# A change to a kernel

A Trainium2 kernel in raw Bass for eight cores. Each change is traced through the code before it is run; then its result is given, and at the end why.

## The inputs

From the reference program:

~~~python
kernel_name = 'mk_recurrent_d1_jaxref_2048_9c1908'
def setup_inputs(seed: int = 0):
    np.random.seed(seed)
    _w = jnp.asarray
    def _L0_attn_setup():
        import jax, jax.numpy as jnp
        import numpy as np
        B, T, FEATS, HEAD = (2, 2048, 2048, 16)
        DIM_HEAD = FEATS // HEAD
        EPS = float(jnp.finfo(jnp.float32).eps)
        def _rms_norm(u, g):
            return u * jax.lax.rsqrt(jnp.mean(u * u, axis=-1, keepdims=True) + EPS) * g
        key = jax.random.key(seed)
        kx, kw = jax.random.split(key)
        x = jax.random.normal(kx, (B, T, FEATS), dtype=jnp.float32)
        W = jax.random.normal(kw, (FEATS, FEATS), dtype=jnp.float32) / np.sqrt(FEATS)
        g1 = jnp.ones((DIM_HEAD,), dtype=jnp.float32)
        g2 = jnp.ones((DIM_HEAD,), dtype=jnp.float32)
        g3 = jnp.ones((DIM_HEAD,), dtype=jnp.float32)
        return {'x': x, 'W': W, 'g1': g1, 'g2': g2, 'g3': g3}
    _L0_attn_in = _L0_attn_setup()
    def _L0_ffn_setup():
        import jax, jax.numpy as jnp
        import numpy as np
        HIDDEN = 2048
        INTER = 8192
        B, S = (4, 1024)
        def _qmatmul(x, w_int8, scale):
            y = jnp.einsum('bsh,ho->bso', x, w_int8.astype(x.dtype))
            return y * scale
        key = jax.random.key(seed)
        ks = jax.random.split(key, 7)
        x = jax.random.normal(ks[0], (B, S, HIDDEN), dtype=jnp.float32)
        w_gate = jax.random.randint(ks[1], (HIDDEN, INTER), -128, 128, dtype=jnp.int32).astype(jnp.int8)
        w_up = jax.random.randint(ks[2], (HIDDEN, INTER), -128, 128, dtype=jnp.int32).astype(jnp.int8)
        w_down = jax.random.randint(ks[3], (INTER, HIDDEN), -128, 128, dtype=jnp.int32).astype(jnp.int8)
        s_gate = jax.random.uniform(ks[4], (INTER,), dtype=jnp.float32) * 0.02 + 0.001
        s_up = jax.random.uniform(ks[5], (INTER,), dtype=jnp.float32) * 0.02 + 0.001
        s_down = jax.random.uniform(ks[6], (HIDDEN,), dtype=jnp.float32) * 0.02 + 0.001
        return {'x': x, 'w_gate': w_gate, 'w_up': w_up, 'w_down': w_down, 's_gate': s_gate, 's_up': s_up, 's_down': s_down}
    _L0_ffn_in = _L0_ffn_setup()
    _d = {
        "L0_attn_x": _L0_attn_in["x"],
        "L0_attn_W": _L0_attn_in["W"],
        "L0_attn_g1": _L0_attn_in["g1"],
        "L0_attn_g2": _L0_attn_in["g2"],
        "L0_attn_g3": _L0_attn_in["g3"],
        "L0_ffn_w_gate": _L0_ffn_in["w_gate"],
        "L0_ffn_w_up": _L0_ffn_in["w_up"],
        "L0_ffn_w_down": _L0_ffn_in["w_down"],
        "L0_ffn_s_gate": _L0_ffn_in["s_gate"],
        "L0_ffn_s_up": _L0_ffn_in["s_up"],
        "L0_ffn_s_down": _L0_ffn_in["s_down"],
    }
    _x0 = _d["L0_attn_x"]
    _d["L0_attn_x"] = jax.random.normal(jax.random.fold_in(jax.random.key(seed), 1), (4, 2048, 2048), dtype=_x0.dtype)
    del _x0
    return _d
~~~

## The kernel

This version passes the check below. Parts that the changes do not touch are left out, as marked.

~~~python
import numpy as np
import ml_dtypes
import concourse.bass as bass
import concourse.mybir as mybir
from concourse.bass_utils import run_bass_kernel_spmd
from contextlib import ExitStack
F32 = mybir.dt.float32
BF16 = mybir.dt.bfloat16
I8 = mybir.dt.int8
AF = mybir.ActivationFunctionType
AX = mybir.AxisListType
ALU = mybir.AluOpType
KB = 1024
NTB = 16
NH = 16
NT = 2048
NC = 2048
ITOT = 8192
SEMAPHORES = (
    "ident_in", "small_in", "consts_set", "gq_set",
    "x_in0", "x_in1", "x_in2", "x_in3", "x_hi0", "x_hi1", "x_hi2", "x_hi3", "xT_in0", "xT_in1",
    "first_in0", "first_in1", "first_in2", "first_gate", "first_up", "first_tanh", "first_gated", "first_fused",
# ... lines 23 to 32 left out
def build():
    nc = bass.Bass("TRN2", target_bir_lowering=False)
    x_in = nc.dram_tensor("x_in", [NT, NC], F32, kind="ExternalInput")
    wt_in = nc.dram_tensor("wt_in", [NC, NC], F32, kind="ExternalInput")
    ws_in = nc.dram_tensor("ws_in", [NC, NC], F32, kind="ExternalInput")
    gs_in = nc.dram_tensor("gs_in", [128, 132], F32, kind="ExternalInput")
    gr_in = nc.dram_tensor("gr_in", [1, 256], F32, kind="ExternalInput")
    wgu_in = nc.dram_tensor("wgu_in", [64, 128, 2, 16, 128], I8, kind="ExternalInput")
    wd_in = nc.dram_tensor("wd_in", [64, 128, 4, 512], I8, kind="ExternalInput")
    sd_in = nc.dram_tensor("sd_in", [1, NC], F32, kind="ExternalInput")
    id_in = nc.dram_tensor("id_in", [128, 128], BF16, kind="ExternalInput")
    out_hbm = nc.dram_tensor("out", [1024, NC], F32, kind="ExternalOutput")
    s_dram = nc.dram_tensor("s_dram", [1024, NC], BF16, kind="Internal")
    base = (nc.sbuf_base + 31) & ~31
    def sb(name, shape, dtype, off):
        return nc.alloc_sbuf_tensor_at(name, shape, dtype, offset=base + off)
# ... lines 49 to 51 left out
    E = sb("E", [128, 24, 1024], BF16, 96 * KB)
    fuse_a = sb("fuse_a", [128, 4, 1024], BF16, 192 * KB)
    fuse_b = sb("fuse_b", [128, 2, 1024], BF16, 202 * KB + 864)
    XS = sb("XS", [128, 2560], BF16, 202 * KB + 864)
# ... lines 56 to 105 left out
    with ExitStack() as ctx:
        PS = ctx.enter_context(nc.psum_tensor("PS", [128, 4096], F32))
        sem = {n: ctx.enter_context(nc.semaphore(n)) for n in SEMAPHORES}
# ... lines 109 to 111 left out
        wt_ld = [ctx.enter_context(nc.semaphore(f"wt_in{i}")) for i in range(8)]
        ws_ld = [ctx.enter_context(nc.semaphore(f"ws_in{i}")) for i in range(16)]
        wgu_ld = [ctx.enter_context(nc.semaphore(f"wgu_in{i}")) for i in range(4)]
        wd_ld = [ctx.enter_context(nc.semaphore(f"wd_in{i}")) for i in range(8)]
        xr_ld = [ctx.enter_context(nc.semaphore(f"xr_in{i}")) for i in range(4)]
        sb_ld = [ctx.enter_context(nc.semaphore(f"sb_in{i}")) for i in range(4)]
        o_st = [ctx.enter_context(nc.semaphore(f"out_st{i}")) for i in range(4)]
# ... lines 119 to 121 left out
        UNITS = ([(tb, q) for q in range(4) for tb in range(4)]
                 + [(tb, q) for tb in range(4, 14) for q in range(4)]
                 + [(14, 0), (14, 1), (15, 0), (15, 1), (14, 2), (14, 3), (15, 2), (15, 3)])
        def unit_bank(i):
            return 512 * ((i + 2) % 6)
        def x_place(tb):
            return tb if tb < 4 else tb % 2
        def x_landed(tb):
            return 16 if tb < 4 else 16 * ((tb - 4) // 2 + 2)
        def last_unit(tb):
            return max(i for i, (tile, q) in enumerate(UNITS) if tile == tb)
        def turn_bank(tb, grp):
            return (2 + 4 * (tb == 1) + grp) % 8
        SLOTS = 24
        def row_block(row):
            return (row + 8) % 16
        def slot_of(s):
            if s < 16:
                return 8 + s // 2, 8 * (s % 2)
            return s - 16, 0
        def column_blocks(s):
            rb, first = slot_of(s)
            if not first:
                return (0, 4)
            return (12, 8) if rb < 12 else (12,)
        def e_slot(h, row):
            return (16 * h + row) % 24
        def first_bank(b, up):
            return 512 * ((6, 0, 4)[b] + up)
        EARLY = 19
        Y_SLOT = (8, 9, 10, 11, 12, 13, 14, 15, 16, 17, 19, 20, 22, 23)
        FILL = (1, 1, 3, 1, 3, 3, 3, 3, 2, 2, 2, 2, 1, 1, 1, 1, 1, 1, 0, 0, 0, 0, 0, 0)
        FILL_0 = (8,) * 2 + (3, 3, 2) * 4 + (2,) * 4 + (1,) * 4 + (2,) * 2
        SUMS = {17: (8, 9, 10, 11), 18: (0, 1), 19: (2,), 20: (3, 4), 21: (5,), 22: (6, 7)}
        def unit_in(h):
            return h + 1
        def U(e):
            return (1, 3, 5)[e] if e < 3 else e + 3
        LATE = EARLY + 3
        def wgu_place(blk):
            return 2 + blk % 2 if blk < 11 else blk % 4
        def wgu_loads(blk):
            return sum(wgu_place(b) == wgu_place(blk) for b in range(blk + 1))
        def fuse_at(blk):
            if blk < 4:
                return fuse_a[:, blk, :]
            if blk < 6:
                return fuse_c[:, blk - 4, :]
            if blk == 10:
                return fuse_e[:, :]
            if blk == 63:
                return fuse_b[:, 0, :]
            return fuse_d[:, {6: 5, 7: 7, 8: 1, 9: 3, 11: 0, 12: 2, 13: 4, 14: 6}.get(blk, blk - 7), :]
        def early_bank(e):
            return 512 * {0: 6, 17: 0}.get(e, 4)
        def late_bank(u):
            return 1024 * ((u - LATE) % 4)
        def down_bank(rt):
            return 512 * ((rt + 4) % 8)
        WS_ORDER = tuple(range(2, 15)) + (1, 15, 0)
        def ws_half(fc, half):
            if fc == 1:
                return fuse_b[:, half, :]
            if 2 <= fc < 7 or fc == 15:
                return rn[:, 2 * min(fc, 7) + half, 1024:2048]
            return ws[fc - 7 if fc else 8][:, 1024 * half:1024 * (half + 1)]
        @block.tensor
        def pe(t):
            t.wait_ge(sem["ident_in"], 16)
            def turn_xn(tb, grp):
                if tb % 2 and grp < 2:
                    t.wait_ge(sem["xn_half"], tb // 2 + 1)
                else:
                    t.wait_ge(sem["xn_set"], tb + 1)
                if tb >= 2:
                    t.wait_ge(sem["xnT_set"], grp + (1 if tb == 2 else 7))
                ofs = 512 * turn_bank(tb, grp)
                for kk in range(4):
# ... lines 200 to 204 left out
                mm.then_inc(sem["xn_turned"], 1)
            def first_matmuls(b, up, half):
                ofs = first_bank(b, up) + 256 * half
                for k in range(16):
                    if b == 0 and up == 0 and k % 4 == 0:
                        grp = k // 4
                        if half == 0 and grp < 2:
                            t.wait_ge(sem["xnT_set"], 5 + grp)
                        elif half == 0:
                            t.wait_ge(sem["xnT_copied"], grp - 1)
                        elif grp < 2:
                            t.wait_ge(sem["xnT_copied"], 3 + grp)
                        else:
                            t.wait_ge(sem["xnT_set"], 9 + grp)
                    mm = t.matmul(PS[:, ofs:ofs + 256], wgu_first[b][:, up, k, :],
                                  xnT_lo[:, k, 256 * half:256 * (half + 1)],
                                  start=(k == 0), stop=(k == 15))
                if half:
                    mm.then_inc(sem["first_up" if up else "first_gate"], 1)
            for tb in range(2):
                for grp in range(4):
# ... lines 226 to 237 left out
            for up in range(2):
                for k in range(16):
                    mm = t.matmul(PS[:, first_bank(2, up):first_bank(2, up) + 512],
                                  wgu_first[2][:, up, k, :], xnT_lo[:, k, 0:512],
                                  start=(k == 0), stop=(k == 15))
                mm.then_inc(sem["first_up" if up else "first_gate"], 1)
            def unit(i, a, b):
                tb, q = UNITS[i]
                if a == 0:
                    if tb >= 4:
                        t.wait_ge(xT_ld[tb % 2], 16 * ((tb - 4) // 2 + 1))
                    if i in (2, 3):
                        t.wait_ge(sem["first_fused"], 3)
                    elif i in (4, 5):
                        t.wait_ge(sem["first_fused"], 2)
                    if i >= 6:
                        t.wait_ge(sem["rn_set"], i - 5)
                pofs = unit_bank(i)
                for k in range(a, b):
                    if tb == 0 and k % 8 == 0:
                        t.wait_ge(wt_ld[2 * q + k // 8], 16)
                    lhsT = (xnT_lo[:, k, 128 * tb:128 * (tb + 1)] if tb < 8
                            else xnT_t[tb % 2][:, k, :])
                    mm = t.matmul(PS[:, pofs:pofs + 512], lhsT,
                                  whT[:, k, 512 * q:512 * (q + 1)],
                                  start=(k == 0), stop=(k == 15))
# ... lines 264 to 272 left out
            def y_matmul(h, m):
                row, n = divmod(m, 2)
                if n == 0:
                    t.wait_ge(sem["z_set"], 16 * h + row + 1)
                if m == 0:
                    t.wait_ge(sem["fbc_set"], h + 1)
                mm = t.matmul(PS[:, 3072 + 512 * n:3584 + 512 * n],
                              rn[:, h, 128 * row_block(row):128 * (row_block(row) + 1)],
                              E[:, e_slot(h, row), 512 * n:512 * (n + 1)],
                              start=(row == 0), stop=(row == 15))
                if m == 31:
                    mm.then_inc(sem["y_done"], 1)
            def early_matmul(e, m):
                blk, half = divmod(U(e), 2)
                up, k = divmod(m, 16)
                pofs = early_bank(e) + 512 * up
                if m == 0:
                    t.wait_ge(wgu_ld[wgu_place(blk)], 16 * wgu_loads(blk))
                    if e == 0:
                        t.wait_ge(sem["first_fused"], 2)
                    elif e == 1:
                        t.wait_ge(sem["rn_set"], 64)
                    elif e <= 16:
                        t.wait_ge(sem["cs_kept"], e - 1)
                        t.wait_ge(sem["cs_copied"], e - 1)
                    elif e == 18:
                        t.wait_ge(sem["cs_kept"], NH)
                        t.wait_ge(sem["cs_copied"], NH)
                elif m == 16:
                    if 2 <= e <= 16:
                        t.wait_ge(sem["frow_set"], e - 1)
                    elif e == 18:
                        t.wait_ge(sem["frow_set"], NH)
                mm = t.matmul(PS[:, pofs:pofs + 512], wgu[wgu_place(blk)][:, up, k, :],
                              xnT_lo[:, k, 512 * half:512 * (half + 1)],
                              start=(k == 0), stop=(k == 15))
                if m == 15:
                    mm.then_inc(sem["early_gate"], 1)
                elif m == 31:
                    mm.then_inc(sem["early_up"], 1)
            def y_row(h, row):
                for n in range(2):
                    y_matmul(h, 2 * row + n)
            def turn_f(h):
                t.wait_ge(sem["f_set"], h + 1)
                t.wait_ge(sem["early_fused"], h + 2)
                t.matmul(PS[0:16, 2560:2688], f_hl[:, :], ident[:, :],
                         start=True, stop=True).then_inc(sem["f_turned"], 1)
            def spread_f(h):
                t.wait_ge(sem["frow_set"], h + 1)
                if h >= 1:
                    t.wait_ge(sem["y_set"], h)
                else:
                    t.wait_ge(sem["sel_set"], 1)
                for jb in range(8):
                    mm = t.matmul(PS[:, 3072 + 128 * jb:3072 + 128 * (jb + 1)], sel[:, jb, :],
                                  frow[:, :], start=True, stop=True)
                mm.then_inc(sem["f_spread"], 1)
            t.wait_ge(sem["consts_set"], 3)
            for h in range(NH):
                t.wait_ge(sem["rnTq_set"], h + 1)
                fill = 0
                for s in range(SLOTS):
                    if h == 0 and s < 2:
                        t.wait_ge(sem["rn_set"], 60 + 2 * s)
                    if SLOTS * h + s >= 2:
# ... lines 339 to 346 left out
                    if h >= 1:
                        if h >= 2 and s < 2:
                            y_row(h - 2, 14 + s)
                        if s == 2:
                            turn_f(h - 1)
                        elif s == 3:
                            spread_f(h - 1)
                        for m in range(fill, fill + FILL[s]):
                            early_matmul(unit_in(h), m)
                        fill += FILL[s]
                        if s in Y_SLOT:
                            y_row(h - 1, Y_SLOT.index(s))
                    else:
                        for m in range(fill, fill + FILL_0[s]):
                            early_matmul(m // 32, m % 32)
                        fill += FILL_0[s]
                    if s == 17:
                        t.wait_ge(sem["early_gated"], unit_in(h) + 1 if h >= 1 else 2)
                    for jb in SUMS.get(s, ()):
                        if jb < 8:
                            parts = [E[:, e_slot(h, row), 128 * jb:128 * (jb + 1)]
                                     for row in range(8)]
                        else:
                            parts = [XS[:, 512 * row + 128 * (jb - 8):512 * row + 128 * (jb - 7)]
                                     for row in range(4)]
                        for i, part in enumerate(parts):
                            mm = t.matmul(PS[:, 2048 + jb:2049 + jb], part, ones_c[:, :],
                                          start=(i == 0), stop=(i == len(parts) - 1))
                        if jb == 7:
                            mm.then_inc(sem["cs_done"], 1)
            y_row(NH - 2, 14)
            y_row(NH - 2, 15)
            t.wait_ge(sem["exp_done"], SLOTS * NH - 1)
            for m in range(32):
                if m == 4:
                    turn_f(NH - 1)
                elif m == 12:
                    spread_f(NH - 1)
                early_matmul(17, m)
            for row in range(2):
                y_row(NH - 1, row)
            t.wait_ge(sem["exp_done"], SLOTS * NH)
            for m in range(32):
                early_matmul(18, m)
                if m % 8 == 7:
                    y_row(NH - 1, 2 + m // 8)
            t.wait_ge(sem["early_fused"], EARLY - 1)
            for tb, part in ([(0, WS_ORDER[:14]), (1, WS_ORDER[:14]), (0, WS_ORDER[14:]),
                              (1, WS_ORDER[14:])] + [(tb, WS_ORDER) for tb in range(2, 8)]):
                pofs = (tb % 2) * 2048
                if tb == 1:
                    t.wait_ge(sem["early_fused"], EARLY)
                    t.wait_ge(sem["y_set"], NH)
                elif tb >= 2:
                    t.wait_ge(sem["s_staged"], tb - 1)
                for fc in part:
                    if tb == 0:
                        if 2 <= fc <= 11:
# ... lines 405 to 407 left out
                    for n in range(4):
                        mm = t.matmul(
                            PS[:, pofs + 512 * n:pofs + 512 * (n + 1)],
                            lhsT, ws_half(fc, n // 2)[:, 512 * (n % 2):512 * (n % 2 + 1)],
                            start=(fc == WS_ORDER[0]), stop=(fc == 0))
                    if fc == 0:
                        mm.then_inc(sem["s_done"], 1)
            for u in range(LATE, 128):
                blk, half = divmod(u, 2)
                pg = late_bank(u)
                w = wgu[wgu_place(blk)]
                if half == 0:
                    t.wait_ge(wgu_ld[wgu_place(blk)], 16 * wgu_loads(blk))
                if u == LATE:
                    t.wait_ge(sem["s_staged"], 7)
                elif u == LATE + 2:
                    t.wait_ge(sem["s_staged"], 8)
                elif u >= LATE + 4:
                    t.wait_ge(sem["fuse_set"], u - LATE - 3)
                for k in range(16):
                    t.matmul(PS[:, pg:pg + 512], w[:, 0, k, :],
                             xnT_lo[:, k, 512 * half:512 * (half + 1)],
                             start=(k == 0), stop=(k == 15))
                for k in range(16):
                    mm = t.matmul(PS[:, pg + 512:pg + 1024], w[:, 1, k, :],
                                  xnT_lo[:, k, 512 * half:512 * (half + 1)],
                                  start=(k == 0), stop=(k == 15))
                mm.then_inc(sem["gu_done"], 1)
            for oc in range(4):
                for q in range(12):
                    grp = 16 * oc + q
                    t.wait_ge(wd_ld[grp % 8], 16 * (grp // 8 + 1))
                    for rt in range(8):
                        if grp == 0:
                            t.wait_ge(sem["fuse_set"], 125 - LATE + rt // 2)
                        elif q == 0:
                            t.wait_ge(sem["dn_scaled"], 8 * (oc - 1) + rt + 1)
                        for u in range(4):
                            mm = t.matmul(PS[:, down_bank(rt):down_bank(rt) + 512],
                                          fuse_at(4 * q + u)[:, 128 * rt:128 * (rt + 1)],
                                          wdb[grp % 8][:, u, :],
                                          start=(q == 0 and u == 0), stop=False)
                        if rt == 7:
                            mm.then_inc(sem["dn_group"], 1)
                for rt in range(8):
                    for q in range(12, 16):
                        grp = 16 * oc + q
                        if rt == 0:
                            t.wait_ge(wd_ld[grp % 8], 16 * (grp // 8 + 1))
                            if grp == 15:
                                t.wait_ge(sem["fuse_set"], 128 - LATE)
                        for u in range(4):
                            mm = t.matmul(PS[:, down_bank(rt):down_bank(rt) + 512],
                                          fuse_at(4 * q + u)[:, 128 * rt:128 * (rt + 1)],
                                          wdb[grp % 8][:, u, :],
                                          start=False, stop=(q == 15 and u == 3))
                        if q == 15:
                            mm.then_inc(sem["dn_done"], 1)
                        elif rt == 7:
                            mm.then_inc(sem["dn_group"], 1)
        @block.vector
        def dve(v):
            def gains():
# ... lines 471 to 489 left out
            def stats(tb):
                for c in range(4):
                    if c == 0:
                        v.wait_ge(x_ld[x_place(tb)], x_landed(tb))
                    elif tb < 4 and c == 2:
                        v.wait_ge(x_hi[tb], 16)
                    v.bn_stats(ln_part[tb % 2][:, c, :],
# ... lines 497 to 504 left out
            def copy_xnT(tb, grp):
                ofs = 512 * turn_bank(tb, grp)
                v.wait_ge(sem["xn_turned"], 4 * tb + grp + 1)
                v.tensor_copy(xnT_lo[:, 4 * grp:4 * (grp + 1), 128 * tb:128 * (tb + 1)],
                              PS[:, ofs:ofs + 512]).then_inc(sem["xnT_set"], 1)
            def first_gate(b):
                ofs = first_bank(b, 0)
                v.wait_ge(sem["first_tanh"], b + 1)
                if b:
                    v.wait_ge(sem["first_fused"], b)
                v.scalar_tensor_tensor(
                    w_sq[1][:, :], w_sq[0][:, :], 1.0, PS[:, ofs:ofs + 512],
                    ALU.add, ALU.mult).then_inc(sem["first_gated"], 1)
            def first_product(b):
                ofs = first_bank(b, 1)
                v.wait_ge(sem["first_gated"], b + 1)
                v.wait_ge(sem["first_up"], b + 1)
                v.scalar_tensor_tensor(
                    fuse_at(b)[:, 0:512], PS[:, ofs:ofs + 512],
                    hgu[:, b:b + 1], w_sq[1][:, :],
                    ALU.mult, ALU.mult).then_inc(sem["first_fused"], 1)
            def sums(i):
                v.wait_ge(sem["w_sq"], i + 1)
                v.reduce_sum(rmsS[i % 2][:, :],
                             bass.AP(w_sq[i % 2], 0, [[512, 128], [128, 4], [1, 128]]),
                             axis=AX.X).then_inc(sem["w_red"], 1)
            def norm(i):
                tb, q = UNITS[i]
                v.wait_ge(sem["w_rs"], 2 * i + 2)
                v.tensor_tensor(
                    bass.AP(rn, 4 * q * 2048 + tb * 128, [[32768, 128], [2048, 4], [1, 128]]),
                    bass.AP(PS, unit_bank(i), [[4096, 128], [128, 4], [1, 128]]),
                    bass.AP(rsv[i % 2], 0, [[8, 128], [1, 4], [0, 128]]),
                    ALU.mult).then_inc(sem["rn_set"], 1)
# ... lines 539 to 554 left out
            def turned_and_scaled(h):
                v.wait_ge(rnT_ld[h % 2], 16 * (h // 2 + 1))
                v.tensor_scalar_mul(rnTq[h % 2][:, :, :], rnT[h % 2][:, :, :],
                                    gv[:, 2:3]).then_inc(sem["rnTq_set"], 1)
            def row_sums(h):
                v.wait_ge(sem["exp_done"], SLOTS * (h + 1))
                v.wait_ge(sem["cs_kept"], h + 1)
                v.wait_ge(sem["cs_copied"], h + 1)
                v.tensor_add(Sc[:, :], S1[h % 2][:, :], S2[h % 2][:, :]).then_inc(sem["s_all"], 1)
                v.wait_ge(sem["s_all"], h + 1)
                v.reciprocal(rS[h % 2][:, :], Sc[:, :]).then_inc(sem["rs_set"], 1)
                v.wait_ge(sem["rs_set"], h + 1)
                if h >= 1:
                    v.wait_ge(sem["f_turned"], h)
                v.tensor_copy(f_hl[:, 0:8], rS[h % 2][:, 0:8]).then_inc(sem["f_high"], 1)
                v.wait_ge(sem["f_high"], h + 1)
                v.tensor_sub(f_hl[:, 8:16], rS[h % 2][:, 0:8],
                             f_hl[:, 0:8]).then_inc(sem["f_set"], 1)
            def rows_of_f(h):
                v.wait_ge(sem["f_turned"], h + 1)
                if h >= 1:
                    v.wait_ge(sem["f_spread"], h)
                v.tensor_copy(frow[:, :], PS[0:16, 2560:2688]).then_inc(sem["frow_set"], 1)
            def keep_f(h):
                v.wait_ge(sem["f_spread"], h + 1)
                if h >= 1:
                    v.wait_ge(sem["z_set"], 16 * h)
                v.tensor_copy(f_bc[:, :], PS[:, 3072:4096]).then_inc(sem["fbc_set"], 1)
            def scale_row(h, row):
                if row == 0:
                    v.wait_ge(sem["fbc_set"], h + 1)
                rb = row_block(row)
                v.scalar_tensor_tensor(
                    E[:, e_slot(h, row), :], f_bc[:, :], rS[h % 2][:, rb:rb + 1],
                    E[:, e_slot(h, row), :], ALU.add, ALU.mult).then_inc(sem["z_set"], 1)
            def result(h):
                v.wait_ge(sem["y_done"], h + 1)
                v.tensor_scalar_mul(rn[:, h, 0:1024], PS[:, 3072:4096],
                                    gv[:, 3:4]).then_inc(sem["y_set"], 1)
            def early_gate(e):
                pofs = early_bank(e)
                v.wait_ge(sem["early_tanh"], e + 1)
                if e >= 1:
                    v.wait_ge(sem["early_fused"], e)
                v.scalar_tensor_tensor(
                    early_g[:, :], early_e[:, :], 1.0, PS[:, pofs:pofs + 512],
                    ALU.add, ALU.mult).then_inc(sem["early_gated"], 1)
            def early_product(e):
                blk, half = divmod(U(e), 2)
                pofs = early_bank(e) + 512
                v.wait_ge(sem["early_gated"], e + 1)
                v.wait_ge(sem["early_up"], e + 1)
                v.scalar_tensor_tensor(
                    fuse_at(blk)[:, 512 * half:512 * (half + 1)], PS[:, pofs:pofs + 512],
                    hgu[:, blk:blk + 1], early_g[:, :],
                    ALU.mult, ALU.mult).then_inc(sem["early_fused"], 1)
            for i in range(64):
                sums(i)
                if i >= 1:
                    norm(i - 1)
                if i % 4 == 3 and 7 <= i < 55:
                    stats((i - 7) // 4 + 4)
                if i == 62:
# ... lines 618 to 622 left out
            for h in range(NH):
                if h >= 1:
# ... lines 625 to 629 left out
                    for row in range(5):
                        scale_row(h - 1, row)
                    early_gate(unit_in(h))
                    for row in range(5, 10):
                        scale_row(h - 1, row)
                else:
                    early_gate(0)
                    early_product(0)
                if h + 1 < NH:
                    if h >= 1:
                        v.wait_ge(sem["att_done"], SLOTS * h)
                    turned_and_scaled(h + 1)
                if h >= 1:
                    for row in range(10, 12):
                        scale_row(h - 1, row)
                    early_product(unit_in(h))
                    for row in range(12, 15):
                        scale_row(h - 1, row)
                else:
                    early_gate(1)
                    early_product(1)
                v.wait_ge(sem["cs_done"], h + 1)
                v.tensor_copy(S2[h % 2][:, 0:8], PS[:, 2048:2056]).then_inc(sem["cs_kept"], 1)
                v.tensor_tensor(S2[h % 2][:, 12:16], PS[:, 2056:2060], S2[h % 2][:, 12:16],
                                ALU.add).then_inc(sem["cs_copied"], 1)
                if h >= 1:
                    scale_row(h - 1, 15)
            row_sums(NH - 1)
            result(NH - 2)
            rows_of_f(NH - 1)
            keep_f(NH - 1)
            for row in range(2):
                scale_row(NH - 1, row)
            for e in (17, 18):
                early_gate(e)
                early_product(e)
                for row in range(6 * (e - 17) + 2, 6 * (e - 16) + 2):
                    scale_row(NH - 1, row)
            for row in range(14, 16):
                scale_row(NH - 1, row)
            result(NH - 1)
            for tb in range(8):
                v.wait_ge(sem["s_done"], tb + 1)
                if tb >= 2:
                    v.wait_ge(s_st[tb % 2], 16 * (tb // 2))
                v.tensor_copy(s_stage[tb % 2][:, :],
                              PS[:, (tb % 2) * 2048:(tb % 2) * 2048 + 2048]).then_inc(sem["s_staged"], 1)
            for u in range(LATE, 128):
                blk, half = divmod(u, 2)
                pu = late_bank(u) + 512
                v.wait_ge(sem["gu_done"], u - LATE + 1)
                v.wait_ge(sem["silu_set"], u - LATE + 1)
                if u == 78:
                    v.wait_ge(s_st[0], 64)
                    v.wait_ge(s_st[1], 64)
                v.scalar_tensor_tensor(
                    fuse_at(blk)[:, 512 * half:512 * (half + 1)], PS[:, pu:pu + 512],
                    suv[:, blk:blk + 1], silu_t[u % 2][:, :],
                    ALU.mult, ALU.mult).then_inc(sem["fuse_set"], 1)
            v.wait_ge(sem["sd_in"], 16)
            def span(i):
                return (0, 512) if i < 31 else (256 * (i - 31), 256 * (i - 30))
            def scale_bank(i):
                oc, rt = divmod(min(i, 31), 8)
                a, b = span(i)
                v.wait_ge(sem["dn_done"], min(i, 31) + 1)
                if i >= 2:
                    v.wait_ge(sem["dn_out"], i - 1)
                v.tensor_tensor(dsc[i % 2][:, a:b], PS[:, down_bank(rt) + a:down_bank(rt) + b],
                                sd_bc[:, 512 * oc + a:512 * oc + b],
                                ALU.mult).then_inc(sem["dn_scaled"], 1)
# ... lines 701 to 714 left out
            for i in range(33):
                if i == 31:
                    scale_bank(32)
                elif i < 30 and i % 8 != 7:
                    scale_bank(i + 1)
                gate_and_add(i)
                if i == 30 or i < 30 and i % 8 == 7:
                    scale_bank(i + 1)
        @block.scalar
        def act(s):
# ... lines 725 to 756 left out
            def root(i):
                s.wait_ge(sem["w_red"], i + 1)
                if i >= 2:
                    s.wait_ge(sem["rn_set"], i - 1)
                s.activation(rsv[i % 2][:, 0:4], rmsS[i % 2][:, :], AF.Ln, bias=eps[:, 1:2],
                             scale=1.0).then_inc(sem["w_rs"], 1)
                s.wait_ge(sem["w_rs"], 2 * i + 1)
                s.activation(rsv[i % 2][:, 0:4], rsv[i % 2][:, 0:4], AF.Exp, bias=0.0,
                             scale=-0.5).then_inc(sem["w_rs"], 1)
            def copy_xnT(tb, grp):
                ofs = 512 * turn_bank(tb, grp)
                s.wait_ge(sem["xn_turned"], 4 * tb + grp + 1)
                s.copy(xnT_lo[:, 4 * grp:4 * (grp + 1), 128 * tb:128 * (tb + 1)],
                       PS[:, ofs:ofs + 512]).then_inc(sem["xnT_copied"], 1)
# ... lines 771 to 786 left out
            for i in range(64):
                pofs = unit_bank(i)
                s.wait_ge(sem["w_done"], i + 1)
                if i >= 2:
                    s.wait_ge(sem["w_red"], i - 1)
                else:
                    s.wait_ge(sem["first_fused"], 3)
                s.activation(w_sq[i % 2][:, :], PS[:, pofs:pofs + 512], AF.Square,
                             bias=0.0, scale=128.0 ** -0.5).then_inc(sem["w_sq"], 1)
                if i >= 1:
                    root(i - 1)
                if i % 4 == 1 and 9 <= i < 57:
                    normalize((i - 9) // 4 + 4)
            s.wait_ge(sem["shift_set"], 2)
            def early_tanh(e):
                blk, pofs = U(e) // 2, early_bank(e)
                s.wait_ge(sem["early_gate"], e + 1)
                if e >= 1:
                    s.wait_ge(sem["early_gated"], e)
                s.activation(early_e[:, :], PS[:, pofs:pofs + 512], AF.Tanh, bias=0.0,
                             scale=hsg[:, blk:blk + 1]).then_inc(sem["early_tanh"], 1)
            for h in range(NH):
                for sl in range(SLOTS):
                    rb, first = slot_of(sl)
                    scores = PS[:, 1024 * (sl % 2):1024 * (sl % 2 + 1)]
                    s.wait_ge(sem["att_done"], SLOTS * h + sl + 1)
                    if first:
                        total = S2[h % 2][:, rb:rb + 1]
                        if h >= 1 and sl == 1:
                            s.wait_ge(sem["cs_done"], h)
                        if rb < 12:
                            dst = XS[:, 512 * (rb - 8):512 * (rb - 8) + 1024]
                        else:
                            scores = PS[:, 1024 * (sl % 2):1024 * (sl % 2) + 512]
                            dst = scores
                    else:
                        dst, total = E[:, e_slot(h, (rb + 8) % 16), :], S1[h % 2][:, rb:rb + 1]
                    s.activation(dst, scores, AF.Exp, bias=shift[:, 1:2], scale=1.0,
                                 accum_out=total).then_inc(sem["exp_done"], 1)
                    if h == 0 and sl == 0:
                        root(63)
                    if h == 0 and sl in (3, 14):
                        early_tanh(sl // 8)
                    elif h >= 1 and sl == 7:
                        early_tanh(unit_in(h))
            for e in range(17, EARLY):
                early_tanh(e)
            for u in range(LATE, 128):
                blk, i = u // 2, u - LATE
                pg = late_bank(u)
                s.wait_ge(sem["gu_done"], i + 1)
                if i >= 2:
                    s.wait_ge(sem["fuse_set"], i - 1)
                s.activation(silu_t[u % 2][:, :], PS[:, pg:pg + 512], AF.Silu,
                             bias=0.0, scale=sgv[:, blk:blk + 1]).then_inc(sem["silu_set"], 1)
            for i in range(33):
                a, b = (0, 512) if i < 31 else (256 * (i - 31), 256 * (i - 30))
                s.wait_ge(sem["dn_scaled"], i + 1)
                if i >= 2:
# ... lines 846 to 849 left out
        def sp_queue(y):
            def load_x(tb):
                y.dma_start(out=x_t[x_place(tb)][:, :],
                            in_=x_in[128 * tb:128 * (tb + 1), :]).then_inc(x_ld[x_place(tb)], 16)
# ... lines 854 to 860 left out
            for tb in range(4, NTB):
# ... lines 862 to 864 left out
                y.dma_start_transpose(
                    out=(xnT_lo[:, :, 128 * tb:128 * (tb + 1)] if tb < 8
                         else xnT_t[tb % 2][:, :, :]),
                    in_=xn_t[tb % 2][:, :]).then_inc(xT_ld[tb % 2], 16)
                if tb + 2 < NTB:
                    load_x(tb + 2)
            y.wait_ge(sem["rn_set"], 59)
            def turn(h):
                y.dma_start_transpose(
                    out=rnT[h % 2][:, :, :], in_=rn[:, h, :]).then_inc(rnT_ld[h % 2], 16)
# ... lines 875 to 884 left out
            y.wait_ge(s_st[1], 64)
            y.wait_ge(sem["gu_done"], 128 - LATE)
            y.dma_start(out=sd_bc[:, :],
                        in_=bass.AP(sd_in, 0, [[0, 128], [1, 2048]])).then_inc(sem["sd_in"], 16)
            def load_x_and_s(i):
                oc, rt = divmod(i, 8)
                y.dma_start(out=xr_t[i % 4][:, :],
                            in_=x_in[128 * rt:128 * (rt + 1),
                                     512 * oc:512 * (oc + 1)]).then_inc(xr_ld[i % 4], 16)
                y.dma_start(out=s_sb[i % 4][:, :],
                            in_=s_dram[128 * rt:128 * (rt + 1),
                                       512 * oc:512 * (oc + 1)]).then_inc(sb_ld[i % 4], 16)
            for i in range(4):
                load_x_and_s(i)
            for i in range(33):
                oc, rt = divmod(min(i, 31), 8)
                a, b = (0, 512) if i < 31 else (256 * (i - 31), 256 * (i - 30))
                y.wait_ge(sem["dn_out"], i + 1)
                y.dma_start(out=out_hbm[128 * rt:128 * (rt + 1), 512 * oc + a:512 * oc + b],
                            in_=outs_t[min(i, 31) % 4][:, a:b]).then_inc(o_st[min(i, 31) % 4], 16)
                if i + 4 < 32:
                    load_x_and_s(i + 4)
            for i in range(4):
                y.wait_ge(o_st[i], 128 if i < 3 else 144)
        @block.gpsimd
        def pool(g):
# ... lines 911 to 922 left out
            for i in range(8):
# ... lines 924 to 926 left out
                g.dma_start(out=whT[:, 8 * kh:8 * kh + 8, 512 * q:512 * (q + 1)],
                            in_=wt_in[1024 * kh:1024 * (kh + 1),
                                      512 * q:512 * (q + 1)].rearrange(
                                "(k p) c -> p k c", k=8)).then_inc(wt_ld[i], 16)
            def load_wgu(blk):
                if blk >= 2:
                    g.wait_ge(wgu_ld[wgu_place(blk)], 16 * (wgu_loads(blk) - 1))
                g.dma_start(out=wgu[wgu_place(blk)][:, :, :, :],
                            in_=wgu_in[blk, :, :, :, :]).then_inc(wgu_ld[wgu_place(blk)], 16)
            def load_ws(fc):
                for half in range(2):
                    g.dma_start(out=ws_half(fc, half),
                                in_=ws_in[128 * fc:128 * (fc + 1),
                                          1024 * half:1024 * (half + 1)]).then_inc(ws_ld[fc], 16)
            g.wait_ge(xT_ld[1], 96)
            load_wgu(0)
            g.wait_ge(sem["att_done"], 1)
            load_wgu(1)
            g.wait_ge(sem["early_up"], 1)
            load_wgu(2)
            for i in range(7):
                g.wait_ge(sem["early_up"], 2 * i + 1 if i else 2)
                load_wgu(i + 3)
                g.wait_ge(sem["y_set"], 2 * i + 2)
                if i >= 2:
                    load_ws(i)
            g.wait_ge(sem["early_up"], 15)
            load_wgu(10)
            g.wait_ge(sem["att_done"], SLOTS * (NH - 1))
            load_ws(7)
            load_ws(9)
            g.wait_ge(sem["early_up"], 17)
            load_wgu(11)
            g.wait_ge(sem["att_done"], SLOTS * NH)
            load_ws(8)
            load_ws(10)
            g.wait_ge(sem["cs_done"], NH)
            load_ws(1)
            g.wait_ge(sem["y_done"], NH - 1)
            for fc in range(11, 15):
                load_ws(fc)
            g.wait_ge(sem["y_done"], NH)
            load_ws(15)
            load_ws(0)
            g.wait_ge(sem["s_done"], 8)
            for blk in range(12, 64):
                if blk >= 15:
                    g.wait_ge(sem["gu_done"], 2 * (blk - 14))
                load_wgu(blk)
            for grp in range(64):
                if grp < 8:
                    g.wait_ge(sem["gu_done"], 2 * (50 + grp // 2))
                else:
                    seen = grp - 7
                    g.wait_ge(sem["dn_group"], seen - seen // 16)
                    if seen % 16 == 0:
                        g.wait_ge(sem["dn_done"], seen // 2)
                    g.wait_ge(wd_ld[grp % 8], 16 * (grp // 8))
                g.dma_start(out=wdb[grp % 8][:, :, :],
                            in_=wd_in[grp, :, :, :]).then_inc(wd_ld[grp % 8], 16)
    return nc
_NC_CACHE = {}
def _get_nc():
    if "nc" not in _NC_CACHE:
        _NC_CACHE["nc"] = build()
    return _NC_CACHE["nc"]
def kernel(L0_attn_x, L0_attn_W, L0_attn_g1, L0_attn_g2, L0_attn_g3,
# ... lines 994 to 996 left out
    W = np.ascontiguousarray(np.asarray(L0_attn_W, dtype=np.float32))
# ... lines 998 to 1037 left out
~~~

## The check

Each version is built for the chip and then run in the instruction-level simulator with its race detector on. The run must end, and the outputs must be finite and agree with the reference within bounds. A version can fail by a data race, a semaphore race, a deadlock, NaN or inf, wrong values, a read of memory that it has not written, or a refusal by the build. The simulator fills memory that was never written with NaN and refuses most reads of bytes that still belong to an earlier tile.

## Change 1, to the kernel above

~~~diff
--- before.py
+++ after.py
@@ -148,13 +148,13 @@
             return (16 * h + row) % 24
         def first_bank(b, up):
             return 512 * ((6, 0, 4)[b] + up)
-        EARLY = 19
+        EARLY = 20
         Y_SLOT = (8, 9, 10, 11, 12, 13, 14, 15, 16, 17, 19, 20, 22, 23)
-        FILL = (1, 1, 3, 1, 3, 3, 3, 3, 2, 2, 2, 2, 1, 1, 1, 1, 1, 1, 0, 0, 0, 0, 0, 0)
-        FILL_0 = (8,) * 2 + (3, 3, 2) * 4 + (2,) * 4 + (1,) * 4 + (2,) * 2
+        FILL = (1, 1, 3, 1, 3, 3, 3, 3, 3, 2, 2, 2, 1, 1, 1, 1, 1, 0, 0, 0, 0, 0, 0, 0)
+        FILL_0 = (8,) * 2 + (4,) * 15 + (3, 2, 3, 3, 2, 3, 4)
         SUMS = {17: (8, 9, 10, 11), 18: (0, 1), 19: (2,), 20: (3, 4), 21: (5,), 22: (6, 7)}
         def unit_in(h):
-            return h + 1
+            return h + 2
         def U(e):
             return (1, 3, 5)[e] if e < 3 else e + 3
         LATE = EARLY + 3
@@ -162,6 +162,10 @@
             return 2 + blk % 2 if blk < 11 else blk % 4
         def wgu_loads(blk):
             return sum(wgu_place(b) == wgu_place(blk) for b in range(blk + 1))
+        def fuse_rows(blk, a, b):
+            if blk == 11 and b <= 512:
+                return XS[:, 2048 + a:2048 + b]
+            return fuse_at(blk)[:, a:b]
         def fuse_at(blk):
             if blk < 4:
                 return fuse_a[:, blk, :]
@@ -173,11 +177,11 @@
                 return fuse_b[:, 0, :]
             return fuse_d[:, {6: 5, 7: 7, 8: 1, 9: 3, 11: 0, 12: 2, 13: 4, 14: 6}.get(blk, blk - 7), :]
         def early_bank(e):
-            return 512 * {0: 6, 17: 0}.get(e, 4)
+            return 512 * {0: 6, 2: 6, 18: 0}.get(e, 4)
         def late_bank(u):
             return 1024 * ((u - LATE) % 4)
         def down_bank(rt):
-            return 512 * ((rt + 4) % 8)
+            return 512 * ((rt + 2 * ((124 - LATE) % 4)) % 8)
         WS_ORDER = tuple(range(2, 15)) + (1, 15, 0)
         def ws_half(fc, half):
             if fc == 1:
@@ -292,16 +296,18 @@
                         t.wait_ge(sem["first_fused"], 2)
                     elif e == 1:
                         t.wait_ge(sem["rn_set"], 64)
-                    elif e <= 16:
-                        t.wait_ge(sem["cs_kept"], e - 1)
-                        t.wait_ge(sem["cs_copied"], e - 1)
-                    elif e == 18:
+                    elif e == 2:
+                        t.wait_ge(sem["early_fused"], 1)
+                    elif e <= 17:
+                        t.wait_ge(sem["cs_kept"], e - 2)
+                        t.wait_ge(sem["cs_copied"], e - 2)
+                    elif e == 19:
                         t.wait_ge(sem["cs_kept"], NH)
                         t.wait_ge(sem["cs_copied"], NH)
                 elif m == 16:
-                    if 2 <= e <= 16:
-                        t.wait_ge(sem["frow_set"], e - 1)
-                    elif e == 18:
+                    if 3 <= e <= 17:
+                        t.wait_ge(sem["frow_set"], e - 2)
+                    elif e == 19:
                         t.wait_ge(sem["frow_set"], NH)
                 mm = t.matmul(PS[:, pofs:pofs + 512], wgu[wgu_place(blk)][:, up, k, :],
                               xnT_lo[:, k, 512 * half:512 * (half + 1)],
@@ -315,7 +321,7 @@
                     y_matmul(h, 2 * row + n)
             def turn_f(h):
                 t.wait_ge(sem["f_set"], h + 1)
-                t.wait_ge(sem["early_fused"], h + 2)
+                t.wait_ge(sem["early_fused"], h + 3)
                 t.matmul(PS[0:16, 2560:2688], f_hl[:, :], ident[:, :],
                          start=True, stop=True).then_inc(sem["f_turned"], 1)
             def spread_f(h):
@@ -382,17 +388,17 @@
                     turn_f(NH - 1)
                 elif m == 12:
                     spread_f(NH - 1)
-                early_matmul(17, m)
+                early_matmul(18, m)
             for row in range(2):
                 y_row(NH - 1, row)
             t.wait_ge(sem["exp_done"], SLOTS * NH)
             for m in range(32):
-                early_matmul(18, m)
+                early_matmul(19, m)
                 if m % 8 == 7:
                     y_row(NH - 1, 2 + m // 8)
             t.wait_ge(sem["early_fused"], EARLY - 1)
-            for tb, part in ([(0, WS_ORDER[:14]), (1, WS_ORDER[:14]), (0, WS_ORDER[14:]),
-                              (1, WS_ORDER[14:])] + [(tb, WS_ORDER) for tb in range(2, 8)]):
+            for tb, part in ([(0, WS_ORDER[:14]), (1, WS_ORDER[:12]), (0, WS_ORDER[14:]),
+                              (1, WS_ORDER[12:])] + [(tb, WS_ORDER) for tb in range(2, 8)]):
                 pofs = (tb % 2) * 2048
                 if tb == 1:
                     t.wait_ge(sem["early_fused"], EARLY)
@@ -444,7 +450,7 @@
                             t.wait_ge(sem["dn_scaled"], 8 * (oc - 1) + rt + 1)
                         for u in range(4):
                             mm = t.matmul(PS[:, down_bank(rt):down_bank(rt) + 512],
-                                          fuse_at(4 * q + u)[:, 128 * rt:128 * (rt + 1)],
+                                          fuse_rows(4 * q + u, 128 * rt, 128 * (rt + 1)),
                                           wdb[grp % 8][:, u, :],
                                           start=(q == 0 and u == 0), stop=False)
                         if rt == 7:
@@ -458,7 +464,7 @@
                                 t.wait_ge(sem["fuse_set"], 128 - LATE)
                         for u in range(4):
                             mm = t.matmul(PS[:, down_bank(rt):down_bank(rt) + 512],
-                                          fuse_at(4 * q + u)[:, 128 * rt:128 * (rt + 1)],
+                                          fuse_rows(4 * q + u, 128 * rt, 128 * (rt + 1)),
                                           wdb[grp % 8][:, u, :],
                                           start=False, stop=(q == 15 and u == 3))
                         if q == 15:
@@ -605,7 +611,7 @@
                 v.wait_ge(sem["early_gated"], e + 1)
                 v.wait_ge(sem["early_up"], e + 1)
                 v.scalar_tensor_tensor(
-                    fuse_at(blk)[:, 512 * half:512 * (half + 1)], PS[:, pofs:pofs + 512],
+                    fuse_rows(blk, 512 * half, 512 * (half + 1)), PS[:, pofs:pofs + 512],
                     hgu[:, blk:blk + 1], early_g[:, :],
                     ALU.mult, ALU.mult).then_inc(sem["early_fused"], 1)
             for i in range(64):
@@ -648,22 +654,25 @@
                 else:
                     early_gate(1)
                     early_product(1)
+                    early_gate(2)
                 v.wait_ge(sem["cs_done"], h + 1)
                 v.tensor_copy(S2[h % 2][:, 0:8], PS[:, 2048:2056]).then_inc(sem["cs_kept"], 1)
                 v.tensor_tensor(S2[h % 2][:, 12:16], PS[:, 2056:2060], S2[h % 2][:, 12:16],
                                 ALU.add).then_inc(sem["cs_copied"], 1)
                 if h >= 1:
                     scale_row(h - 1, 15)
+                else:
+                    early_product(2)
             row_sums(NH - 1)
             result(NH - 2)
             rows_of_f(NH - 1)
             keep_f(NH - 1)
             for row in range(2):
                 scale_row(NH - 1, row)
-            for e in (17, 18):
+            for e in (18, 19):
                 early_gate(e)
                 early_product(e)
-                for row in range(6 * (e - 17) + 2, 6 * (e - 16) + 2):
+                for row in range(6 * (e - 18) + 2, 6 * (e - 17) + 2):
                     scale_row(NH - 1, row)
             for row in range(14, 16):
                 scale_row(NH - 1, row)
@@ -683,7 +692,7 @@
                     v.wait_ge(s_st[0], 64)
                     v.wait_ge(s_st[1], 64)
                 v.scalar_tensor_tensor(
-                    fuse_at(blk)[:, 512 * half:512 * (half + 1)], PS[:, pu:pu + 512],
+                    fuse_rows(blk, 512 * half, 512 * (half + 1)), PS[:, pu:pu + 512],
                     suv[:, blk:blk + 1], silu_t[u % 2][:, :],
                     ALU.mult, ALU.mult).then_inc(sem["fuse_set"], 1)
             v.wait_ge(sem["sd_in"], 16)
@@ -825,11 +834,11 @@
                                  accum_out=total).then_inc(sem["exp_done"], 1)
                     if h == 0 and sl == 0:
                         root(63)
-                    if h == 0 and sl in (3, 14):
+                    if h == 0 and sl in (2, 10, 18):
                         early_tanh(sl // 8)
                     elif h >= 1 and sl == 7:
                         early_tanh(unit_in(h))
-            for e in range(17, EARLY):
+            for e in range(18, EARLY):
                 early_tanh(e)
             for u in range(LATE, 128):
                 blk, i = u // 2, u - LATE
@@ -944,14 +953,18 @@
             load_wgu(1)
             g.wait_ge(sem["early_up"], 1)
             load_wgu(2)
-            for i in range(7):
-                g.wait_ge(sem["early_up"], 2 * i + 1 if i else 2)
+            g.wait_ge(sem["early_up"], 2)
+            load_wgu(3)
+            for i in range(1, 7):
+                g.wait_ge(sem["early_up"], 2 * i + 1)
                 load_wgu(i + 3)
-                g.wait_ge(sem["y_set"], 2 * i + 2)
-                if i >= 2:
-                    load_ws(i)
+                if i >= 3:
+                    g.wait_ge(sem["y_set"], 2 * i)
+                    load_ws(i - 1)
             g.wait_ge(sem["early_up"], 15)
             load_wgu(10)
+            g.wait_ge(sem["y_set"], 14)
+            load_ws(6)
             g.wait_ge(sem["att_done"], SLOTS * (NH - 1))
             load_ws(7)
             load_ws(9)
@@ -971,11 +984,11 @@
             g.wait_ge(sem["s_done"], 8)
             for blk in range(12, 64):
                 if blk >= 15:
-                    g.wait_ge(sem["gu_done"], 2 * (blk - 14))
+                    g.wait_ge(sem["gu_done"], 2 * blk - LATE - 6)
                 load_wgu(blk)
             for grp in range(64):
                 if grp < 8:
-                    g.wait_ge(sem["gu_done"], 2 * (50 + grp // 2))
+                    g.wait_ge(sem["gu_done"], 122 - LATE + 2 * (grp // 2))
                 else:
                     seen = grp - 7
                     g.wait_ge(sem["dn_group"], seen - seen // 16)
~~~

### Trace

1. The hunks in order.
 - EARLY 19→20, so LATE 22→23. FILL and FILL_0 are redistributed, and `unit_in(h)` becomes h+2.
 - `fuse_rows` sends block 11's first half to XS columns 2048–2559.
 - `early_bank`: e=2 moves to bank 6, e=18 to bank 0. `down_bank` depends on LATE.
 - `early_matmul`, `turn_f`: waits shifted by one unit. Tail units become 18 and 19.
 - The S matmul order is split at 12 for tb 1.
 - DVE and ACT gain unit 2 in head 0.
 - Pool: load_ws is moved later, and the `gu_done` thresholds change.

2. Fill counts. FILL: 1+1+3+1=6, then 3×4=12 gives 18, slot 8 gives 3 (21), 2×3 gives 27, five 1s give 32. FILL_0: 16 + 60 = 76, then 3+2+3+3+2+3+4=20, total 96 = 3 units. FILL_0 has 2+15+7=24 entries. Heads 1–15 run units 3–17, and the tail runs 18 and 19: 20 units in all.

3. U(e): e=0,1,2 → 1,3,5 and e=3..19 → 6..22. Halves 0,2,4 come from the first stage. LATE=23 starts at block 11 half 1, and unit 22 (e=19) is block 11 half 0. Every half is produced once.

4. Does LATE odd lose the weight wait? `if half == 0: t.wait_ge(wgu_ld...)` is skipped at u=23, but e=19 waited for block 11 on the same PE queue at m=0. Block 11 is at place 11%4=3. It is overwritten by block 15, which waits for `gu_done` 2·15−23−6=1, the completion of u=23. For block b the previous user is b−4, whose last unit 2b−7 gives count 2b−7−23+1=2b−29. This matches the formula.

5. Places at blocks 12, 13, 14: places 0, 1, 2, loaded after `s_done` 8. Place 2 last held block 10 (10%2=0); e=17 and 18 are units 20, 21. Both precede S on PE, so s_done 8 covers them. Places 0 and 1 are first used at block 12, and their region is hidden; the timing is unchanged.

6. Early loads. Block 2 (unit 5, e=2) goes to place 2 after `early_up` 1: block 0 (also place 2, unit 1 = e 0) is done. Block 3, place 3, waits for `early_up` 2: block 1 (unit 3, e 1) is done. Block 4, place 2, i=1, waits for 3: block 2 done. Block 5 waits for 5: e=3,4 are units 6,7, block 3. Block i+3 waits for 2i+1, matching. Block 10 waits for 15: e=13,14 are units 16,17, block 8, done. Block 11 waits for 17: e=15,16 are units 18,19, block 9, done.

7. Does a Pool wait block PE? Block 4 is needed by e=5 (head 3) and its load waits only for early_up 3 (head 0). Block 5 is needed at e=7 (head 5) and waits for early_up 5 (e=4, head 2). At i=3: early_up 7 (e=6, head 4), block 6 loaded for e=9 (head 7), then y_set 6, ws 2. At i=4: early_up 9 (head 6), block 7 for e=11 (head 9); y_set 6 is head 5's result, available around head 7. At i=6: y_set 10 precedes block 9's load by program order, and block 9 is needed at e=15 (head 13). y_set 12 precedes block 10, needed at e=17 (head 15); result(11) comes in head 13. Block 11 is needed in the tail, after `att_done` 360 and y_set 14; result(13) falls about head 15. No cycle appears.

8. ws targets: `rn[:, 2*min(fc,7)+half, 1024:2048]`. fc=2 writes rn heads 4,5 upper halves and waits for y_set 6, i.e. heads 0–5 finished. fc=5 (heads 10,11) waits at i=6 for y_set 12; fc=6 (12,13) for y_set 14. All match the old y_set 2i+2 for fc=i.

9. Can head 0 wait on itself? e=2, m=0 is at cumulative 64: 16+48 = slot 14. It waits `early_fused` 1. The DVE runs gate 0, product 0, then turned_and_scaled(1), gate 1, product 1, gate 2. Product 0 needs e=0 complete: 32 fills at slot 5. Tanh 0 follows exp slot 2; it needs m=15, done at slot 1. Tanh 1 follows exp 10; e=1's m=15 is index 47, within slot 9 (16+4·8=48). Tanh 2 follows exp 18; e=2's m=15 is index 79, cumulative through slot 16 = 76, slot 17 = 79, slot 18 = 81. So index 79 is issued in slot 18.

10. Is slot 18 of PE blocked by exp 18 not yet complete? The loop's hidden wait concerns the score bank for the slot (two alternating), so slot 18's scores need exp 16. PE issues slot 18's fill after its scores; exp 18 completes, then ACT blocks on early_gate 3, which needs index 79 only. Tanh 2 also waits for early_gated 2.

11. At slot 17, does `if s == 17: t.wait_ge(sem["early_gated"], ... else 2)` cover bank 4 for the sums? Sums write PS[2048:2060], bank 4, where e=1's gate lies. early_gated 2 is gate 1, so bank 4 has been read. Its up bank 5 is not touched by the sums. For h≥1 `unit_in(h)+1` = h+3 counts gates 0..h+2. Tanh 3+ at slot 7: m=15 by cumulative 18 at slot 7, reached.

12. Does head 0's y/f bank conflict with e=2 in banks 6,7? PE's spread_f(0) writes 3072–4095 in head 1, slot 3. `turn_f(0)` first waits `early_fused` 3, so product 2 has read bank 7 and gate 2 bank 6. e=2 overwrites e=0's banks after early_fused 1, product 0. DVE: product 2 waits `early_up` 3, PE head 0 slot 23 (index 95); it precedes head 1's row_sums. No cycle: cs_done 1 needs only PE.

13. e=3 in head 1 uses bank 4, waits cs_kept 1 and cs_copied 1, which DVE issues before product 2. Bank 5 at m=16 waits frow_set 1: turn_f(0) wrote 2560, and it waited early_fused 3, covering e=1. At head 1 slot 2, turn_f is issued before m≥16 (cumulative 16+ is slot 7). For h=2, turn_f(1) waits early_fused 4, e=3. Consistent.

14. Tail: e=18 is in banks 0,1; the PE waited exp_done 383, i.e. slots 0..22 of head 15. Slot 22 even used banks 0,1; done. turn_f(15) at m=4 waits early_fused 18, e=0..17; DVE product 17 occurs in head 15. e=19 in bank 4 waits cs 16, frow_set 16.

15. XS: block 11 half 0 goes to columns 2048–2559 at e=19's product. XS readers are sums in slot 17 and exp writers at `512*(rb-8)` up to 1024 wide; rb=11 reaches 2560. Head 15's sums precede e=19 on PE, and cs_done 16 is waited by DVE before. But XS overlaps fuse_b at the same offset: fuse_b is 4096 bytes, XS columns 0–2047. Columns 2048+ lie outside it, at byte 4096–5119. Does another buffer overlap those bytes later? Lines 56–105 are left out; XS ends at 202K+864+5120 = 207K+864, close to the end, and a later alias is not printed.

16. Why half 0 only: fuse_d slot 0 may alias s_stage or E. Half 1, u=23, writes `fuse_at(11)[512:]` in fuse_d, as before, after result(15) and s staging on DVE. The printed `u == 78` wait on s_st is for other fuse_d or later addresses. Before, unit 22 and 23 of block 11 wrote at this point, so half 1 keeps its time. Half 0 earlier goes only to XS. `fuse_rows(11, 128rt, ...)`: rt 0–3 have b≤512, rt 4–7 read fuse_d 512+. Correct.

17. The S split: tb 0 first 14, tb 1 first 12, tb 0 last two, tb 1 last four. tb 1 waits for early_fused 20 and y_set 16 before banks 4–7. That wait repeats harmlessly. ws weights: ws_ld waits sit under `if tb == 0` in partly hidden lines 405–407; every fc in tb 1's first 12 was waited in tb 0's first 14, and 12, 13 entries likewise. tb 0 needs `early_fused` 19, product 18 having read bank 1. tb 0 uses banks 0–3. Start flag at fc 2, stop at fc 0: kept.

18. Can tb 0's S wait on a load that waits on a later PE step? load_ws(15) needs y_done 16; y rows 6..15 of head 15 fall in hidden lines 405–407 under `2 <= fc <= 11`, ten rows, in tb 0's first 14. fc=1 and 11–14 wait only earlier events. It closes as far as printed.

19. Late banks: (u−23)%4, u=23 in banks 0,1. Even S tiles use banks 0–3, odd 4–7. u=23 and 24 write banks 0–3 after s_staged 7 (tile 6); u=LATE+2=25 waits 8. u≥27 waits fuse_set u−26: unit u−4 counts u−4−23+1. Good.

20. down_bank: (124−23)%4=101%4=1, rt+2. Unit 124 has banks 2,3, matched by rt 0,1, with `fuse_set` 125−23+rt//2=102: counts units 23..124. Rt 6,7 → banks 0,1, unit 127 ((104)%4=0). Correct; the DVE uses the same function.

21. wdb first loads: gu_done 122−23+2(grp//2)=99, 101, 103, 105. Total is 105, the limit. Old: 100,102,104,106. Count 99 completes unit 121, block 60; grp 0,1 then replace block 60's place 0 if wdb aliases it, same as the old 100 (units 22..121). Good. sp's `gu_done` 128−LATE = 105 is met.

22. Silu and the DVE alternate by u%2: silu i≥2 waits fuse_set i−1, independent of parity. `silu_t[1]` is first used now at u=23; the aliasing is hidden but both buffers were used in succession before. The `u == 78` wait comes after enough stores for tile completion, unchanged.

23. fuse_c for block 4/5 (units 8–11) and fuse_d for 6..10 are written one head earlier. Unit 5 (block 2) is written to fuse_a in head 0 rather than head 1; fuse_a at 192K–200K. Unit 8 (e=5) now writes fuse_c in head 3 instead of 4, unit 12 fuse_d[5] in head 7 instead of 8. What those bytes hold is in lines left out, so they cannot be judged here. Fuse_a already takes halves 0 in the first stage and unit 1 and 3 in head 0, so block 2's second half has a like lifetime.

24. Weighing: banks, counters, weight slots and the odd LATE all line up. The riskiest new access is block 11's half in XS columns 2048–2559; on the printed lines it is closed by `v.wait_ge(sem["exp_done"], SLOTS * (h + 1))` in `row_sums(NH - 1)` for the exp writer of rb=11 and by fuse_b ending at column 2048. Hidden aliases remain the uncertainty. The forecast is a pass.

Verdict before the run: it passes the check (chance of passing: 77 in 100).

### Result

The version passed the check. It also gave the right result on a Trainium2 chip.

## Why change 1 passed

A near version deadlocked:

~~~text
DeadlockException: Deadlock detected!
simulate(): machine quiescent with 5 timeline(s) still parked — deadlock:
  Core 0: DVE waits for PE, PE waits for PL, PL waits for DVE.
  Core 0: DVE is stuck at I-12460 (EventSemaphore, just before kernel.py:598): y_done (Sem156) is 1 and must be >= 2. PE I-2308 (Matmult, kernel.py:283) would add 1, but comes 9 instructions after I-2299, where PE is stuck; 14 more instructions would add to it.
[cut]
~~~

From that version to this one:

~~~diff
--- before.py
+++ after.py
@@ -954,12 +954,16 @@
             g.wait_ge(sem["early_up"], 1)
             load_wgu(2)
-            for i in range(7):
-                g.wait_ge(sem["early_up"], 2 * i + 1 if i else 2)
+            g.wait_ge(sem["early_up"], 2)
+            load_wgu(3)
+            for i in range(1, 7):
+                g.wait_ge(sem["early_up"], 2 * i + 1)
                 load_wgu(i + 3)
-                g.wait_ge(sem["y_set"], 2 * i + 2)
-                if i >= 2:
-                    load_ws(i)
+                if i >= 3:
+                    g.wait_ge(sem["y_set"], 2 * i)
+                    load_ws(i - 1)
             g.wait_ge(sem["early_up"], 15)
             load_wgu(10)
+            g.wait_ge(sem["y_set"], 14)
+            load_ws(6)
             g.wait_ge(sem["att_done"], SLOTS * (NH - 1))
             load_ws(7)
~~~

The riskiest place is the Pool queue, where a weight load stands behind waits for attention results. Reading the code, block i+3 is first needed by e=2i+3, now in head 2i+1, one head earlier than before. `y_set` 2i comes from `result(2i-1)`, whose last row `y_row(h - 2, 14 + s)` is issued in that head at slot 1, after slot 0 has already issued `early_matmul(5, 0)`-style work.

The near version kept `g.wait_ge(sem["y_set"], 2 * i + 2)` in the loop, so block 4 stood behind `y_set` 2. In head 3, PE at slot 0 needed block 4, Pool held it for `result(1)`, and DVE held that for `y_done` 2, which PE adds at slot 1. The message shows this ring: DVE waits for PE, PE for PL, PL for DVE, with `y_done` 1 and the adding matmul 9 instructions beyond the stuck one. The message does not name I-2299, but on the printed lines the only PE wait for a Pool load between `y_done` 1 (head 2, slot 1) and `y_done` 2 (head 3, slot 1) is e=5's wait for block 4 at m=0.

Now blocks 4 to 6 wait on no `y_set`. Block 7 stands behind `y_set` 6, met in head 7, and is needed in head 9; the two-head gap repeats through block 10, since `y_set` 14 now follows `load_wgu(10)`. `load_ws(i - 1)` after `y_set` 2i still protects the same `rn` heads. In the kernel before change 1, `unit_in(h)` of h+1 put e=5 in head 4, after `result(1)`.

The trace in hindsight. The forecast was right. Step 7 decided it: it set the head of each need (4 in head 3, 6 in head 7, 7 in head 9) beside the heads of `y_set` 6, 12 and 14, and all recount correctly. It worked by heads only and did not say that slot 0's fill precedes slot 1's last y row, the exact margin the near version lacked. Step 23 is wrong in one detail: `fuse_at` puts block 10 in `fuse_e`, so only blocks 6 to 9 go to `fuse_d`, and unit 21 stays in the tail, as before. Step 12's "cs_done 1 needs only PE" is too short, since PE at slot 17 first waits for `early_gated` 2; DVE issues that gate before its own wait for `cs_done`, so no cycle follows. In step 5, place 1 is first used by block 13, not 12. None of these changes the forecast. Step 10 rested on the left-out wait before the scores, step 18 on lines 405–407, steps 15 and 23 on unprinted aliases of `XS`, `fuse_c`, `fuse_d` and `fuse_e`; the pass settles these for the tested run in the simulator, and the chip's correct result agrees.

To carry over. When a change moves a consumer of Pool-loaded weights to an earlier head, recheck every wait queued ahead of that load, slot by slot, for a result that the same consumer engine issues only later.
